# A change to a kernel

A Trainium2 kernel in raw Bass. Each change is traced through the code before it is run; then its result is given, and at the end why.

## The inputs

From the reference program:

~~~python
kernel_name = 'mk_conv_seq_d2_conv_nchw512_25f242'
~~~

The reference program's inputs, by name, type and shape:

~~~text
x: float32 [8, 512, 32, 32]
L0_conv_gamma: float32 [512]
L0_conv_beta: float32 [512]
L0_conv_w_qkv: float32 [1536, 512]
L0_conv_b_qkv: float32 [1536]
L0_conv_w_proj: float32 [512, 512]
L0_conv_b_proj: float32 [512]
L1_conv_gn_gamma: float32 [512]
L1_conv_gn_beta: float32 [512]
L1_conv_q_w: float32 [512, 512]
L1_conv_q_b: float32 [512]
L1_conv_k_w: float32 [512, 512]
L1_conv_k_b: float32 [512]
L1_conv_v_w: float32 [512, 512]
L1_conv_v_b: float32 [512]
L1_conv_proj_w: float32 [512, 512]
L1_conv_proj_b: float32 [512]
~~~

## The kernel

This version passes the check below. Parts that the changes do not touch are left out, as marked.

~~~python
from contextlib import ExitStack
import concourse.bass as bass
from concourse import mybir
ALU = mybir.AluOpType
ACT = mybir.ActivationFunctionType
AX = mybir.AxisListType
F32 = mybir.dt.float32
F32R = mybir.dt.float32r
P = 128
B, C, N = 8, 512, 1024
HEADS, GROUPS = 8, 32
HD = C // HEADS
KT = C // P
MT = N // P
HALF = 512
NH = N // HALF
PAIRS = HEADS // 2
BLK = 2 * MT
GRP = HALF // P
SCALE0 = float(HD) ** -0.5
SCALE1 = float(C) ** -0.5
EPS0, EPS1 = 1e-5, 1e-6
LOWEST = -3.4028234e38
S_PRE = 4 + 2
S_PAIR = BLK + 2 + KT
S_POST = S_PRE + (PAIRS - 1) * S_PAIR + BLK + KT
S_BATCH = S_POST + KT + MT // 2 + MT
T_PAIR = 2 * BLK
T_POST = PAIRS * T_PAIR
T_BATCH = T_POST + 2 + 2 * MT
# ... lines 31 to 33 left out
O_BATCH = O_PV1 + NH * KT
M_BATCH = PAIRS * BLK + MT
R_BATCH = 4 * PAIRS + NH
G_BATCH = 4 * PAIRS
E_PAIR = 5
E_K1 = 4 + (PAIRS - 1) * E_PAIR + 1
E_V1 = E_K1 + KT
E_BATCH = E_V1 + MT // 2
GN_STEPS = NH * KT + 4
assert S_BATCH % 2 == 0 and S_PAIR % 2 == 0 and S_POST % 2 == 0 and T_BATCH % 2 == 0 and O_BATCH % 2 == 0
def attention_blocks(nc, x, wq0, wk0, wv0, wp0, bq0, bk0, bv0, bp0, g0, be0,
                     wq1, wk1, wv1, wp1, bq1, bk1, bv1, bp1, g1, be1, ident, gmean, out):
    with ExitStack() as ctx:
        def sb(name, shape, dt=F32):
            return ctx.enter_context(nc.sbuf_tensor(name, shape, dt))
        def sem(name):
            return ctx.enter_context(nc.semaphore(name))
        def dram(name, shape):
            return nc.dram_tensor(name, shape, F32, kind="Internal").ap()
        WQK_D = dram("wqk_split", [PAIRS + 1, P, 2 * KT * 2 * P])
        WV_D = dram("wv_split", [P, 2 * KT * C])
        WP_D = dram("wp_split", [PAIRS, P, 2 * C])
        M1_D = dram("m1_split", [P, 2 * KT * C])
        M2_D = dram("m2_split", [P, 2 * KT * C])
        R_D = dram("inverse_sums", [2, GRP, P])
        base = (nc.sbuf_base + 31) // 32 * 32
        sb("arena", [P, 3 * KT * N])
        def at(name, shape, k, dt=F32):
            return nc.alloc_sbuf_tensor_at(name, shape, dt, offset=base + 4 * k)
        xin = at("xin", [P, KT, N], 0)
# ... lines 64 to 69 left out
        kq = sb("kq", [P, 8, N], F32R)
        pt = sb("pt", [P, 2 * MT * HALF], F32R)
        pr = sb("pr", [P, 2, N])
        vp = sb("vp", [P, MT, 4 * HD], F32R)
        wqk = sb("wqk", [P, 2, KT, 2 * P], F32R)
# ... lines 75 to 78 left out
        osum = sb("osum", [P, HALF])
# ... lines 80 to 86 left out
        bst = sb("bst", [P, KT, NH, 6])
        mv = sb("mv", [P, KT, 2])
        gs = sb("gs", [P, 8, KT])
        expo = sb("expo", [P, KT])
        nmax = sb("nmax", [P, 4])
        rmax = sb("rmax", [P, 4])
        pspare = sb("pspare", [P, 1])
        spare = sb("spare", [P, 8])
        rsum = sb("rsum", [P, 2, GRP])
        rinv = sb("rinv", [P, 2, GRP])
        rb = sb("rb", [P, 2, HALF])
        sps = [ctx.enter_context(nc.psum_tensor(f"sps{i}", [P, N], F32)) for i in range(2)]
        tps = [ctx.enter_context(nc.psum_tensor(f"tps{i}", [P, HALF], F32)) for i in range(2)]
        ops = [ctx.enter_context(nc.psum_tensor(f"ops{i}", [P, HALF], F32)) for i in range(2)]
        BQ0, BK0, BV0, BP0, G0, BE0, BQ1, BK1, BV1, BP1, G1, BE1 = range(12)
        KB1, TWC, BO0, BO1 = range(4)
        ptv = pt[:].rearrange("p (l m n) -> p l m n", l=2, m=MT)
        wbig = [pt[:, i * 2 * KT * C:(i + 1) * 2 * KT * C].rearrange("p (l k n) -> p l k n", l=2, k=KT)
                for i in range(2)]
        wv = kq[:, 0:4, :].rearrange("p a n -> p (a n)").rearrange("p (l k n) -> p l k n", l=2, k=KT)
        pts = [[ptv[:, 0], ptv[:, 1]], [pb_hi[:], pb_lo[:]]]
        vpx = vp[:].rearrange("p m (x d) -> p m x d", x=4)
        v32x = v32[:].rearrange("p m (q e d) -> p m q e d", q=PAIRS, e=2)
        wqkf = wqk[:].rearrange("p l k n -> p (l k n)").bitcast(F32)
        wpf = wp[:].rearrange("p l n -> p (l n)").bitcast(F32)
        wvf = kq[:, 0:4, :].rearrange("p a n -> p (a n)").bitcast(F32)
        LOW, HIGH = slice(0, HD), slice(HD, P)
        own = (LOW, HIGH)
        other = (HIGH, LOW)
        s_ready = [sem("s_ready0"), sem("s_ready1")]
        s_free = [sem("s_free0"), sem("s_free1")]
        t_ready = [sem("t_ready0"), sem("t_ready1")]
        t_done = sem("t_done")
        hi_done = sem("hi_done")
        o_ready = [sem("o_ready0"), sem("o_ready1")]
        o_done = sem("o_done")
        raw_max = sem("raw_max")
        maxed = sem("maxed")
        inv_done = sem("inv_done")
        r_mid = sem("r_mid")
        r_in = sem("r_in")
        o_moved = sem("o_moved")
        o_mul = sem("o_mul")
        o_hi = sem("o_hi")
        o_split = sem("o_split")
        o_scaled = sem("o_scaled")
        ev_hi = sem("ev_hi")
        first_head = sem("first_head")
        k_dup = sem("k_dup")
        vp_done = sem("vp_done")
# ... lines 137 to 145 left out
        wqk_in = sem("wqk_in")
        wp_in = sem("wp_in")
        wv_in = sem("wv_in")
# ... lines 149 to 157 left out
        p_one = sem("p_one")
        def s_unit(b, u):
            return u % 2, b * (S_BATCH // 2) + u // 2
        def s_pair(b, p, j):
            return j % 2, b * (S_BATCH // 2) + p * (S_PAIR // 2) + (S_PRE + j) // 2
        def o_unit(b, u):
            return u % 2, b * (O_BATCH // 2) + 1 + u // 2
        def o_count(b, u):
            return b * O_BATCH + 2 + u + 1 + 2
# ... lines 167 to 172 left out
        def _(sp):
# ... lines 174 to 202 left out
            sp.dma_start(xin[:], x[0]).then_inc(x_in, 16)
            sp.dma_start(wvf, WV_D).then_inc(wv_in, 16)
            sp.dma_start(wqkf, WQK_D[0]).then_inc(wqk_in, 16)
            sp.dma_start(wpf, WP_D[0]).then_inc(wp_in, 16)
            sp.wait_ge(x_in, 16)
            sp.dma_start(y[:], xin[:]).then_inc(y_in, 16)
            def spread_inverse(c, slot):
                sp.wait_ge(inv_done, c + 1)
                sp.dma_start(R_D[slot].rearrange("g p -> p g"), rinv[:, slot, :],
                             allow_slow_non_contiguous=True).then_inc(r_mid, 16)
                sp.wait_ge(r_mid, 16 * (c + 1))
                src = R_D[slot].rearrange("g p -> (g p)").rearrange("(a n) -> a n", a=1)
                sp.dma_start(rb[:, slot, :], src.broadcast_to([P, HALF])).then_inc(r_in, 16)
            def after_qk(k_unit, q_unit, weights, q_too):
                sp.wait_ge(s_free[k_unit[0]], k_unit[1] + 2)
                for t in range(2, 6):
                    if t == 5 and q_too:
                        sp.wait_ge(s_free[q_unit[0]], q_unit[1] + 2)
                    a, z = own[t % 2], other[t % 2]
                    sp.dma_start(kq[z, t, :].bitcast(F32), kq[a, t, :].bitcast(F32)).then_inc(k_dup, 16)
                sp.wait_ge(s_ready[q_unit[0]], q_unit[1] + 1)
                sp.dma_start(wqkf, weights).then_inc(wqk_in, 16)
            with sp.Fori(0, B) as b:
                following = sp.snap((b + 1) % B)
                after_qk(s_unit(b, 4), s_unit(b, 5), WQK_D[1], True)
                with sp.Fori(0, PAIRS - 1) as p:
                    for g in range(4):
                        spread_inverse(b * R_BATCH + p * 4 + g, g % 2)
                    after_qk(s_pair(b, p, BLK + 2), s_pair(b, p, BLK + 3), WQK_D[p + 2], False)
                    proj = s_pair(b, p, BLK + 1 + KT)
                    sp.wait_ge(s_ready[proj[0]], proj[1] + 1)
                    sp.dma_start(wpf, WP_D[p + 1]).then_inc(wp_in, 16)
                for g in range(4):
                    spread_inverse(b * R_BATCH + 4 * (PAIRS - 1) + g, g % 2)
                pv = o_unit(b, O_GN1 - 2)
                sp.wait_ge(o_ready[pv[0]], pv[1] + 1)
                sp.dma_start(pt[:, 0:2 * KT * C].bitcast(F32), M1_D).then_inc(m_in, 16)
                sp.dma_start(pt[:, 2 * KT * C:].bitcast(F32), M2_D).then_inc(m_in, 16)
                pv = o_unit(b, O_GN1 - 1)
                sp.wait_ge(y_in, b * 16 + 16)
                sp.wait_ge(o_ready[pv[0]], pv[1] + 1)
                sp.dma_start(xin[:], x[bass.ds(following, 1)].rearrange("b p k n -> (b p) k n")).then_inc(x_in, 16)
                proj = s_unit(b, S_POST - 1)
                sp.wait_ge(s_ready[proj[0]], proj[1] + 1)
                sp.dma_start(wpf, WP_D[0]).then_inc(wp_in, 16)
                for h in range(NH):
                    spread_inverse(b * R_BATCH + 4 * PAIRS + h, h)
                    for c in range(KT):
                        sp.wait_ge(o_done, o_count(b, O_PV1 + h * KT + c))
                        cols = slice(h * HALF, (h + 1) * HALF)
                        sp.dma_start(out[b, :, c, cols], y[:, c, cols]).then_inc(y_out, 16)
                    if h == 0:
                        unit = s_unit(b, S_BATCH - 1)
                        sp.wait_ge(s_ready[unit[0]], unit[1] + 1)
                        sp.dma_start(wvf, WV_D).then_inc(wv_in, 16)
                sp.wait_ge(x_in, b * 16 + 32)
                sp.wait_ge(y_out, b * (16 * KT * NH) + 16 * KT * NH)
                sp.dma_start(y[:], xin[:]).then_inc(y_in, 16)
            sp.wait_ge(y_in, 16 * (B + 1))
            sp.wait_ge(wv_in, 16 * (B + 1))
            sp.wait_ge(x_in, 16 * (B + 1))
            sp.wait_ge(wqk_in, 16 * (B * PAIRS + 1))
            sp.wait_ge(wp_in, 16 * (B * PAIRS + 1))
        @block.tensor
        def _(pe):
            mm = nc.tensor.matmul
            def by_vector(dst, w, col):
                for c in range(KT):
                    for k in range(KT):
                        ins = mm(dst[:, c:c + 1], w[:, k, c * P:(c + 1) * P], vec[:, col, k:k + 1],
                                 start=k == 0, stop=k == KT - 1)
                return ins
            def product():
                for c in range(KT):
                    for k in range(KT):
                        ins = mm(sps[c // 2][:, c % 2 * HALF:(c % 2 + 1) * HALF], xin[:, k, c * P:(c + 1) * P],
                                 y[:, k, 0:C], start=k == 0, stop=k == KT - 1)
                    ins.then_inc(p_mm, 1)
# ... lines 281 to 288 left out
            for k in range(KT):
                last = mm(ops[1][:, 2 * KT:2 * KT + 1], ones[:], bb[:, k:k + 1], start=k == 0, stop=k == KT - 1)
            last.then_inc(p_mm, 1)
            product()
            pe.wait_ge(p_in, loaded[5])
# ... lines 294 to 299 left out
            def s_take(unit):
                pe.wait_ge(s_free[unit[0]], unit[1] + 1)
                return sps[unit[0]]
            def split_mm(dst, left, right):
                n = len(left)
                for k in range(n):
                    for i, (a, w) in enumerate(((0, 0), (0, 1), (1, 0))):
                        ins = mm(dst, left[k][a], right[k][w], start=k == 0 and i == 0,
                                 stop=k == n - 1 and i == 2)
                return ins
            def cut(t, lo, hi):
                return [[t[:, l, k, lo:hi] for l in range(2)] for k in range(KT)]
            def gn_matmul(b, which, u, i):
                bank, n = o_unit(b, u + i)
                pe.wait_ge(o_done, o_count(b, u + i) - 2)
                pe.wait_ge(gn_stat, b * (2 * (KT + 1)) + which * (KT + 1) + KT + i)
                src = mv[:, :, 0] if i == 0 else gs[:, 1, :]
                mm(ops[bank][:, 0:KT], gm[:], src, start=True, stop=True).then_inc(o_ready[bank], 1)
            def two_halves(unit, left, right, arrival=None):
                dst = s_take(unit)
                for k in range(KT):
                    if arrival is not None:
                        pe.wait_ge(gn_lo, arrival + k + 1)
                    for h in range(2):
                        for i, (a, w) in enumerate(((0, 0), (0, 1), (1, 0))):
                            last = mm(dst[:, h * HALF:(h + 1) * HALF], left(h, k, a), right(h, k, w),
                                      start=k == 0 and i == 0, stop=k == KT - 1 and i == 2)
                last.then_inc(s_ready[unit[0]], 1)
            def v_units(b, first, w, arrival=None):
                for m in range(0, MT, 2):
                    two_halves(s_unit(b, first + m // 2), lambda h, k, a: xn[:, a, k, (m + h) * P:(m + h + 1) * P],
                               lambda h, k, l: w[:, l, k, :], arrival if m == 0 else None)
            def channel_unit(unit, w, lo, arrival=None):
                two_halves(unit, lambda h, k, a: w[:, a, k, lo:lo + P],
                           lambda h, k, l: xn[:, l, k, h * HALF:(h + 1) * HALF], arrival)
            def scores0(unit, i):
                head, m = i // MT, i % MT
                dst = s_take(unit)
                for h in range(NH):
                    for l in range(2):
                        last = mm(dst[:, h * HALF:(h + 1) * HALF], kq[:, head, m * P:(m + 1) * P],
                                  kq[:, 2 + 2 * l + head, h * HALF:(h + 1) * HALF], start=l == 0, stop=l == 1)
                last.then_inc(s_ready[unit[0]], 1)
            def transposes(t, unit, i):
                pe.wait_ge(s_free[unit[0]], unit[1] + 2)
                for h in range(2):
                    pe.wait_ge(t_done, t + h + 1)
                    for j in range(4):
                        last = nc.tensor.transpose(tps[h][:, j * P:(j + 1) * P],
                                                   pr[:, i % 2, (4 * h + j) * P:(4 * h + j + 1) * P], idn[:])
                    last.then_inc(t_ready[h], 1)
            def pv0(b, p, g):
                if g == 0:
                    pe.wait_ge(vp_done, b * PAIRS + p + 1)
                pe.wait_ge(o_done, b * O_BATCH + p * 4 + (2 + g + 1))
                pe.wait_ge(t_done, b * T_BATCH + p * T_PAIR + (2 * GRP * (g + 1) + 2))
                head = g // 2
                for m in range(MT):
                    for l in range(2):
                        last = mm(ops[g % 2][:], vp[:, m, head * P:(head + 1) * P], pts[g % 2][l][:, m, :],
                                  start=m == 0 and l == 0, stop=m == MT - 1 and l == 1)
                last.then_inc(o_ready[g % 2], 1)
            def projection(b, p, h, units):
                pe.wait_ge(o_split, b * G_BATCH + p * 4 + (h + 3 + 1))
                for j, unit in enumerate(units):
                    dst = s_take(unit)
                    for c in range(2):
                        t = 2 * j + c
                        last = split_mm(dst[:, c * HALF:(c + 1) * HALF],
                                        [[wp[:, l, t * P:(t + 1) * P] for l in range(2)]],
                                        [[kq[:, 6 + l, h * HALF:(h + 1) * HALF] for l in range(2)]])
                    last.then_inc(s_ready[unit[0]], 1)
            def pair(b, p, unit_of, more):
                pe.wait_ge(k_dup, b * (64 * PAIRS) + p * 64 + 64)
                scores0(unit_of(0), 0)
                scores0(unit_of(1), 1)
                for i in range(BLK):
                    if i + 2 < BLK:
                        scores0(unit_of(i + 2), i + 2)
                    if i and i % GRP == 0:
                        pv0(b, p, i // GRP - 1)
                    transposes(b * T_BATCH + p * T_PAIR + 2 * i, unit_of(i), i)
                pe.wait_ge(wp_in, b * (16 * PAIRS) + p * 16 + 16)
                projection(b, p, 0, (unit_of(BLK), unit_of(BLK + 1)))
                pv0(b, p, 3)
                if more:
                    pe.wait_ge(wqk_in, b * (16 * PAIRS) + p * 16 + 32)
                    channel_unit(unit_of(BLK + 2), wqk, P)
                    channel_unit(unit_of(BLK + 3), wqk, 0)
                at = BLK + (4 if more else 2)
                projection(b, p, 1, (unit_of(at), unit_of(at + 1)))
            gn_matmul(0, 0, -2, 0)
            gn_matmul(0, 0, -2, 1)
            with pe.Fori(0, B) as b:
                pe.wait_ge(wv_in, b * 16 + 16)
                v_units(b, 0, wv, b * (2 * KT))
                pe.wait_ge(wqk_in, b * (16 * PAIRS) + 16)
                channel_unit(s_unit(b, 4), wqk, P)
                channel_unit(s_unit(b, 5), wqk, 0)
                with pe.Fori(0, PAIRS - 1) as p:
                    pair(b, p, lambda j: s_pair(b, p, j), True)
                pair(b, PAIRS - 1, lambda j: s_unit(b, S_PRE + (PAIRS - 1) * S_PAIR + j), False)
                gn_matmul(b, 1, O_GN1, 0)
                gn_matmul(b, 1, O_GN1, 1)
                pe.wait_ge(m_in, b * 32 + 32)
                for c in range(KT):
                    channel_unit(s_unit(b, S_POST + c), wbig[0], c * P, b * (2 * KT) + KT if c == 0 else None)
                for h in range(NH):
                    pe.wait_ge(t_done, b * T_BATCH + (T_POST + h + 1))
                    split_mm(tps[h][:], cut(tw, 0, P), cut(xn, h * HALF, (h + 1) * HALF)).then_inc(t_ready[h], 1)
                v_units(b, S_POST + KT, wbig[1])
                def scores1(i):
                    unit = s_unit(b, S_POST + KT + MT // 2 + i)
                    dst = s_take(unit)
                    for h in range(NH):
                        last = split_mm(dst[:, h * HALF:(h + 1) * HALF], cut(xn, i * P, (i + 1) * P),
                                        [[kq[:, l * KT + k, h * HALF:(h + 1) * HALF] for l in range(2)]
                                         for k in range(KT)])
                    last.then_inc(s_ready[unit[0]], 1)
                def pv1(h):
                    pe.wait_ge(t_done, b * T_BATCH + (T_POST + 2 + 2 * GRP * (h + 1) + 2))
                    for c in range(KT):
                        bank, n = o_unit(b, O_PV1 + h * KT + c)
                        pe.wait_ge(o_done, o_count(b, O_PV1 + h * KT + c) - 2)
                        split_mm(ops[bank][:],
                                 [[v[:, m, l * C + c * P:l * C + (c + 1) * P] for l in range(2)] for m in range(MT)],
                                 [[ptv[:, l, m, :] for l in range(2)] for m in range(MT)]).then_inc(o_ready[bank], 1)
                scores1(0)
                scores1(1)
# ... lines 429 to 439 left out
        def _(act):
            def hi_of(dst, src, bias, sem, scale=1.0):
                nc.scalar.activation(dst, src, ACT.Identity, bias=bias, scale=scale).then_inc(sem, 1)
            def group_norm(b, src, which):
                act.wait_ge(gn_coef, b * 2 + (which + 1))
                for k in range(KT):
                    hi_of(xn[:, 0, k, :], src[:, k, :], gs[:, 3, k:k + 1], gn_hi, gs[:, 6, k:k + 1])
            def filled(unit):
                act.wait_ge(s_ready[unit[0]], unit[1] + 1)
                return sps[unit[0]]
            def exp(i, m, unit, free):
                act.wait_ge(maxed, m + 1)
                if free is not None:
                    act.wait_ge(t_ready[1], free)
                nc.scalar.activation(pr[:, i % 2, :], sps[unit[0]][:], ACT.Exp, bias=nmax[:, i % 4:i % 4 + 1],
                                     accum_out=rsum[:, i // GRP % 2, i % GRP:i % GRP + 1]).then_inc(s_free[unit[0]], 1)
            def p_hi(t, i, buf):
                for h in range(2):
                    act.wait_ge(t_ready[h], t + 1)
                    dst = pts[buf][0][:, 4 * h:4 * h + 4, i % GRP * P:(i % GRP + 1) * P]
                    nc.scalar.activation(dst, tps[h][:].rearrange("p (m n) -> p m n", m=4),
                                         ACT.Identity, bias=0.0).then_inc(hi_done, 1)
            def move(b, p, g):
                e = g // 2
                act.wait_ge(o_ready[g % 2], b * (O_BATCH // 2) + p * 2 + (1 + g // 2 + 1))
                act.wait_ge(o_done, b * O_BATCH + p * 4 + (2 + g + 2))
                nc.scalar.activation(otmp[own[e], :], ops[g % 2][other[e], :], ACT.Identity,
                                     bias=0.0).then_inc(o_moved, 1)
            def v_hi(p):
                src = v32x[:, :, p] if isinstance(p, int) else v32[:, :, bass.ds(p * 2 * HD, 2 * HD)].rearrange(
                    "p m (e d) -> p m e d", e=2)
                nc.scalar.activation(vpx[:, :, 0::3, :], src, ACT.Identity, bias=0.0).then_inc(ev_hi, 1)
            def qk_hi(unit, slot, col, p):
                src = filled(unit)
                for e in range(2):
                    bias = vec[own[e], col, p:p + 1] if isinstance(p, int) else vec[own[e], col, bass.ds(p, 1)]
                    hi_of(kq[own[e], slot + e, :], src[own[e], :], bias, ev_hi)
            def pair(b, p, unit_of, more):
                tn = b * (T_BATCH // 2) + p * BLK
                m = b * M_BATCH + p * BLK
                exp(0, m, unit_of(0), None)
                exp(1, m + 1, unit_of(1), None)
                for i in range(BLK):
                    g = i // GRP
                    if i % GRP == 0:
                        act.wait_ge(o_ready[g % 2], b * (O_BATCH // 2) + p * 2 + (1 + g // 2))
                    if i == GRP:
                        act.wait_ge(y_in, b * 16 + 16)
                    p_hi(tn + i, i, g % 2)
                    if i + 2 < BLK:
                        exp(i + 2, m + i + 2, unit_of(i + 2), tn + i + 1)
                    if i and i % GRP == 0:
                        move(b, p, g - 1)
                move(b, p, 3)
                if more:
                    v_hi(p + 1)
                    qk_hi(unit_of(BLK + 2), 2, BK0, p + 1)
                    qk_hi(unit_of(BLK + 3), 0, BQ0, p + 1)
            act.wait_ge(x_in, 16)
            group_norm(0, xin, 0)
            with act.Fori(0, B) as b:
                for u in range(MT // 2):
                    unit = s_unit(b, u)
                    src = filled(unit)
                    nc.scalar.activation(v32[:, 2 * u:2 * u + 2, :], src[:].rearrange("p (m c) -> p m c", m=2),
                                         ACT.Identity, bias=0.0).then_inc(s_free[unit[0]], 1)
                qk_hi(s_unit(b, 4), 2, BK0, 0)
                qk_hi(s_unit(b, 5), 0, BQ0, 0)
                for u in range(2, 4):
                    unit = s_unit(b, u)
                    act.wait_ge(s_free[unit[0]], unit[1] + 2)
                v_hi(0)
                with act.Fori(0, PAIRS - 1) as p:
                    pair(b, p, lambda j: s_pair(b, p, j), True)
                pair(b, PAIRS - 1, lambda j: s_unit(b, S_PRE + (PAIRS - 1) * S_PAIR + j), False)
# ... lines 515 to 526 left out
                for i in range(MT):
                    if i == GRP:
                        bank, n = o_unit(b, O_PV1 + KT - 1)
                        act.wait_ge(o_ready[bank], n + 1)
                    p_hi(tn + i, i, 0)
                    if i + 2 < MT:
# ... lines 533 to 535 left out
        def _(dve):
# ... lines 537 to 539 left out
            for n, s in enumerate((s_free[0], s_free[1], t_done, t_done, o_done, o_done)):
                op.memset(spare[:, n:n + 1], 0.0).then_inc(s, 1)
            dve.wait_ge(c_in, 16 * 14)
            dve.wait_ge(p_one, 2)
# ... lines 544 to 581 left out
            def filled(unit):
                dve.wait_ge(s_ready[unit[0]], unit[1] + 1)
                return sps[unit[0]]
            def gn_stats(src, k, h):
                op.bn_stats(bst[:, k, h, :], src[:, k, h * HALF:(h + 1) * HALF]).then_inc(gn_step, 1)
            def gn_mean(b, which):
                dve.wait_ge(gn_step, b * (2 * GN_STEPS) + (which * GN_STEPS + NH * KT))
                op.memset(spare[:, 6:7], 0.0)
                for k in range(KT):
                    op.bn_aggr(mv[:, k, :], bst[:, k, :, :].rearrange("p h s -> p (h s)")).then_inc(gn_stat, 1)
            def gn_deviation(b, which, u):
                step0 = b * (2 * GN_STEPS) + (which * GN_STEPS + NH * KT)
                dve.wait_ge(gn_stat, b * (2 * (KT + 1)) + (which * (KT + 1) + KT))
                bank, n = o_unit(b, u)
                dve.wait_ge(o_ready[bank], n + 1)
                op.tensor_tensor(gs[:, 0, :], mv[:, :, 0], ops[bank][:, 0:KT], ALU.subtract).then_inc(gn_step, 1)
                op.tensor_copy(gs[:, 2, :], ops[bank][:, 0:KT]).then_inc(o_done, 1)
                dve.wait_ge(gn_step, step0 + 1)
                op.tensor_tensor(gs[:, 4, :], gs[:, 0, :], gs[:, 0, :], ALU.mult).then_inc(gn_step, 1)
                dve.wait_ge(gn_step, step0 + 2)
                op.tensor_tensor(gs[:, 1, :], gs[:, 4, :], mv[:, :, 1], ALU.add).then_inc(gn_stat, 1)
            def gn_variance(b, u, eps):
                bank, n = o_unit(b, u + 1)
                dve.wait_ge(o_ready[bank], n + 1)
                op.tensor_scalar(gs[:, 5, :], ops[bank][:, 0:KT], eps, None, ALU.add).then_inc(o_done, 1)
            def gn_coefficients(b, which, u, gamma, beta):
                step0 = b * (2 * GN_STEPS) + (which * GN_STEPS + NH * KT)
                dve.wait_ge(gn_pow, b * 2 + (which + 1))
                op.tensor_tensor(gs[:, 6, :], gs[:, 7, :], vec[:, gamma, :], ALU.mult).then_inc(gn_step, 1)
                dve.wait_ge(o_done, o_count(b, u))
                dve.wait_ge(gn_step, step0 + 3)
                op.tensor_tensor(gs[:, 4, :], gs[:, 2, :], gs[:, 6, :], ALU.mult).then_inc(gn_step, 1)
                dve.wait_ge(gn_step, step0 + 4)
                op.tensor_tensor(gs[:, 3, :], vec[:, beta, :], gs[:, 4, :], ALU.subtract).then_inc(gn_coef, 1)
                dve.wait_ge(gn_coef, b * 2 + (which + 1))
            def gn_apply(b, which, src, k):
                done = b * (2 * KT) + (which * KT + k)
                if k >= 2:
                    dve.wait_ge(gn_lo, done - 1)
                op.tensor_scalar(pr[:, k % 2, :], src[:, k, :], gs[:, 6, k:k + 1], gs[:, 3, k:k + 1],
                                 ALU.mult, ALU.add).then_inc(gn_val, 1)
                dve.wait_ge(gn_val, done + 1)
                dve.wait_ge(gn_hi, done + 1)
                op.tensor_tensor(xn[:, 1, k, :], pr[:, k % 2, :], xn[:, 0, k, :].bitcast(F32),
                                 ALU.subtract).then_inc(gn_lo, 1)
            def lo_of(dst, src, bias, hi, sem):
                op.scalar_tensor_tensor(out=dst, in0=src, scalar=bias, in1=hi.bitcast(F32), op0=ALU.add,
                                        op1=ALU.subtract).then_inc(sem, 1)
            def vec_of(col, e, p):
                return vec[own[e], col, p:p + 1] if isinstance(p, int) else vec[own[e], col, bass.ds(p, 1)]
            def k_lo(unit, e0, p):
                src = filled(unit)
                for e in range(2):
                    dve.wait_ge(ev_hi, e0 + e + 1)
                    lo_of(kq[own[e], 4 + e, :], src[own[e], :], vec_of(BK0, e, p), kq[own[e], 2 + e, :],
                          s_free[unit[0]] if e else first_head)
            def q_lo(unit, e0, p):
                src = filled(unit)
                for e in range(2):
                    dve.wait_ge(ev_hi, e0 + e + 1)
                    lo_of(kq[other[e], e, :], src[own[e], :], vec_of(BQ0, e, p), kq[own[e], e, :],
                          s_free[unit[0]] if e else first_head)
            def v_lo(e0, p):
                src = v32x[:, :, p] if isinstance(p, int) else v32[:, :, bass.ds(p * 2 * HD, 2 * HD)].rearrange(
                    "p m (e d) -> p m e d", e=2)
                dve.wait_ge(ev_hi, e0 + 1)
                op.tensor_tensor(vpx[:, :, 1:3, :], src, vpx[:, :, 0::3, :].bitcast(F32),
                                 ALU.subtract).then_inc(vp_done, 1)
            def row_max(unit, m, i):
                src = filled(unit)
                op.tensor_reduce(out=nmax[:, i % 4:i % 4 + 1], in_=src[:], axis=AX.X, op=ALU.max,
                                 negate=True).then_inc(maxed, 1)
            def p_lo_part(m, i, buf):
                for h in range(2):
                    dve.wait_ge(hi_done, m * 2 + h + 1)
                    cols = slice(i % GRP * P, (i % GRP + 1) * P)
                    hi, lo = (t[:, 4 * h:4 * h + 4, cols] for t in pts[buf])
                    op.tensor_tensor(lo, tps[h][:].rearrange("p (m n) -> p m n", m=4), hi.bitcast(F32),
                                     ALU.subtract).then_inc(t_done, 1)
            def inverse(unit, i):
                dve.wait_ge(s_free[unit[0]], unit[1] + 2)
                slot = i // GRP % 2
                op.reciprocal(rinv[:, slot, :], rsum[:, slot, :]).then_inc(inv_done, 1)
            def joined(b, p, g):
                e = g // 2
                c = b * G_BATCH + p * 4 + g
                dve.wait_ge(o_moved, c + 1)
                dve.wait_ge(o_split, c + 1)
                op.tensor_tensor(osum[own[e], :], ops[g % 2][own[e], :], otmp[own[e], :], ALU.add).then_inc(o_done, 1)
            def add_projection(b, h, units, last):
                cols = slice(h * HALF, (h + 1) * HALF)
                for j, unit in enumerate(units):
                    src = filled(unit)
                    if not last:
                        two = y[:, 2 * j:2 * j + 2, cols]
                        op.tensor_tensor(two, src[:].rearrange("p (c n) -> p c n", c=2), two,
                                         ALU.add).then_inc(s_free[unit[0]], 1)
                        continue
                    for c in range(2):
                        t = 2 * j + c
                        op.scalar_tensor_tensor(out=y[:, t, cols], in0=src[:, c * HALF:(c + 1) * HALF],
                                                scalar=der[:, BO0, t:t + 1], in1=y[:, t, cols], op0=ALU.add,
                                                op1=ALU.add).then_inc(s_free[unit[0]] if c else first_head, 1)
                    dve.wait_ge(s_free[unit[0]], unit[1] + 2)
                    for c in range(2):
                        gn_stats(y, 2 * j + c, h)
            def pair(b, p, unit_of, more):
                m = b * M_BATCH + p * BLK
                row_max(unit_of(0), m, 0)
                row_max(unit_of(1), m + 1, 1)
                for i in range(BLK):
                    if i + 2 < BLK:
                        row_max(unit_of(i + 2), m + i + 2, i + 2)
                    if i > 1 and i % GRP == 1:
                        joined(b, p, i // GRP - 1)
                    if i % GRP == GRP - 1:
                        inverse(unit_of(i), i)
                    p_lo_part(m + i, i, i // GRP % 2)
                dve.wait_ge(y_in, b * 16 + 16)
                add_projection(b, 0, (unit_of(BLK), unit_of(BLK + 1)), not more)
                joined(b, p, 3)
                if more:
                    e0 = b * E_BATCH + p * E_PAIR + E_PAIR
                    v_lo(e0, p + 1)
                    k_lo(unit_of(BLK + 2), e0 + 1, p + 1)
                    q_lo(unit_of(BLK + 3), e0 + 3, p + 1)
                at = BLK + (4 if more else 2)
                add_projection(b, 1, (unit_of(at), unit_of(at + 1)), not more)
            dve.wait_ge(x_in, 16)
            for k in range(KT):
                for h in range(NH):
                    gn_stats(xin, k, h)
            gn_mean(0, 0)
            gn_deviation(0, 0, -2)
            gn_variance(0, -2, EPS0)
            gn_coefficients(0, 0, -2, G0, BE0)
            for k in range(KT):
                gn_apply(0, 0, xin, k)
            with dve.Fori(0, B) as b:
                k_lo(s_unit(b, 4), b * E_BATCH, 0)
                q_lo(s_unit(b, 5), b * E_BATCH + 2, 0)
                v_lo(b * E_BATCH + 4, 0)
                with dve.Fori(0, PAIRS - 1) as p:
                    pair(b, p, lambda j: s_pair(b, p, j), True)
                pair(b, PAIRS - 1, lambda j: s_unit(b, S_PRE + (PAIRS - 1) * S_PAIR + j), False)
                gn_mean(b, 1)
                gn_deviation(b, 1, O_GN1)
# ... lines 729 to 732 left out
                for c in range(KT):
                    unit = s_unit(b, S_POST + c)
                    src = filled(unit)
                    dve.wait_ge(ev_hi, b * E_BATCH + (E_K1 + c + 1))
                    lo_of(kq[:, KT + c, :], src[:], der[:, KB1, c:c + 1], kq[:, c, :], s_free[unit[0]])
                for h in range(NH):
                    dve.wait_ge(t_ready[h], b * (T_BATCH // 2) + (T_POST // 2 + 1))
                    op.tensor_scalar(trow[:, h * HALF:(h + 1) * HALF], tps[h][:], t0[:], None, ALU.add).then_inc(t_done, 1)
                for u in range(MT // 2):
                    unit = s_unit(b, S_POST + KT + u)
                    src = filled(unit)
                    dve.wait_ge(ev_hi, b * E_BATCH + (E_V1 + u + 1))
                    op.tensor_tensor(v[:, 2 * u:2 * u + 2, C:], src[:].rearrange("p (m c) -> p m c", m=2),
                                     v[:, 2 * u:2 * u + 2, 0:C].bitcast(F32), ALU.subtract).then_inc(s_free[unit[0]], 1)
                dve.wait_ge(t_done, b * T_BATCH + (T_POST + 2 + 2))
                m = b * M_BATCH + PAIRS * BLK
                def row_max1(i):
                    unit = s_unit(b, S_POST + KT + MT // 2 + i)
                    src = filled(unit)
                    op.memset(spare[:, 7:8], 0.0)
                    op.tensor_tensor_reduce(out=src[:], in0=src[:], in1=trow[:], scale=1.0, scalar=LOWEST,
                                            op0=ALU.add, op1=ALU.max,
                                            accum_out=rmax[:, i % 4:i % 4 + 1]).then_inc(raw_max, 1)
                    dve.wait_ge(raw_max, b * MT + i + 1)
                    op.tensor_scalar(nmax[:, i % 4:i % 4 + 1], rmax[:, i % 4:i % 4 + 1], -1.0, None,
                                     ALU.mult).then_inc(maxed, 1)
                def residual(h, c):
                    if c == 0:
                        dve.wait_ge(r_in, b * (16 * R_BATCH) + 16 * (4 * PAIRS + h + 1))
                    u = O_PV1 + h * KT + c
                    bank, n = o_unit(b, u)
                    cols = slice(h * HALF, (h + 1) * HALF)
                    dve.wait_ge(o_ready[bank], n + 1)
                    op.tensor_tensor(osum[:], ops[bank][:], rb[:, h, :], ALU.mult).then_inc(o_scaled, 1)
                    dve.wait_ge(o_scaled, b * (NH * KT) + (h * KT + c + 1))
                    op.scalar_tensor_tensor(out=y[:, c, cols], in0=osum[:], scalar=der[:, BO1, c:c + 1],
                                            in1=y[:, c, cols], op0=ALU.add, op1=ALU.add).then_inc(o_done, 1)
                    dve.wait_ge(o_done, o_count(b, u))
                row_max1(0)
                row_max1(1)
                for i in range(MT):
                    if i + 2 < MT:
                        row_max1(i + 2)
                    if i == 1:
                        dve.wait_ge(x_in, b * 16 + 32)
# ... lines 778 to 803 left out
        def _(pool):
            op = nc.gpsimd
            def group_norm(b, u):
                pool.wait_ge(o_done, o_count(b, u + 1))
                op.tensor_tensor(gs[:, 7, :], gs[:, 5, :], expo[:], ALU.pow).then_inc(gn_pow, 1)
            def pair(b, p):
                for g in range(4):
                    c = b * G_BATCH + p * 4 + g
                    w = own[g // 2]
                    cols = slice(g % 2 * HALF, (g % 2 + 1) * HALF)
                    pool.wait_ge(o_done, b * O_BATCH + p * 4 + (2 + g + 3))
                    pool.wait_ge(r_in, b * (16 * R_BATCH) + p * 64 + 16 * (g + 1))
                    op.tensor_tensor(kq[w, 6, cols], osum[w, :], rb[w, g % 2, :], ALU.mult).then_inc(o_hi, 1)
                    pool.wait_ge(o_hi, c + 1)
                    op.tensor_tensor(osum[w, :], osum[w, :], rb[w, g % 2, :], ALU.mult).then_inc(o_mul, 1)
                    pool.wait_ge(o_mul, c + 1)
                    op.tensor_tensor(kq[w, 7, cols], osum[w, :], kq[w, 6, cols].bitcast(F32),
                                     ALU.subtract).then_inc(o_split, 1)
            pool.wait_ge(p_one, 2)
            op.memset(pspare[:], 0.0).then_inc(o_split, 1)
            group_norm(0, -2)
            with pool.Fori(0, B) as b:
                with pool.Fori(0, PAIRS) as p:
                    pair(b, p)
                group_norm(b, O_GN1)
                group_norm(b, O_GN0)
    return nc
def kernel(**inputs):
# ... lines 832 to 835 left out
    def arr(name):
        return _np.asarray(inputs[name])
    def column(a):
        return _np.ascontiguousarray(a.reshape(-1, P).T)
# ... lines 840 to 852 left out
    for name, a in given.items():
        a = _np.ascontiguousarray(a)
        arrays[f"in_{name}"] = a
        args[name] = nc.dram_tensor(f"in_{name}", a.shape, _mybir.dt.from_np(a.dtype), kind="ExternalInput").ap()
    args["out"] = nc.dram_tensor("out_x", (B, P, KT, N), _mybir.dt.float32, kind="ExternalOutput").ap()
# ... lines 858 to 862 left out
~~~

## The check

Each version is built for the chip and then run in the instruction-level simulator with its race detector on. The run must end, and the outputs must be finite and agree with the reference within bounds. A version can fail by a data race, a semaphore race, a deadlock, NaN or inf, wrong values, a read of memory that it has not written, or a refusal by the build. The simulator fills memory that was never written with NaN and refuses most reads of bytes that still belong to an earlier tile.

## Change 1, to the kernel above

~~~diff
--- before.py
+++ after.py
@@ -21,7 +21,7 @@
 SCALE1 = float(C) ** -0.5
 EPS0, EPS1 = 1e-5, 1e-6
 LOWEST = -3.4028234e38
-S_PRE = 4 + 2
+S_PRE = 2 + MT // 2
 S_PAIR = BLK + 2 + KT
 S_POST = S_PRE + (PAIRS - 1) * S_PAIR + BLK + KT
 S_BATCH = S_POST + KT + MT // 2 + MT
@@ -90,7 +90,7 @@
         expo = sb("expo", [P, KT])
         nmax = sb("nmax", [P, 4])
         rmax = sb("rmax", [P, 4])
-        pspare = sb("pspare", [P, 1])
+        pspare = sb("pspare", [P, 3])
         spare = sb("spare", [P, 8])
         rsum = sb("rsum", [P, 2, GRP])
         rinv = sb("rinv", [P, 2, GRP])
@@ -103,13 +103,12 @@
         ptv = pt[:].rearrange("p (l m n) -> p l m n", l=2, m=MT)
         wbig = [pt[:, i * 2 * KT * C:(i + 1) * 2 * KT * C].rearrange("p (l k n) -> p l k n", l=2, k=KT)
                 for i in range(2)]
-        wv = kq[:, 0:4, :].rearrange("p a n -> p (a n)").rearrange("p (l k n) -> p l k n", l=2, k=KT)
         pts = [[ptv[:, 0], ptv[:, 1]], [pb_hi[:], pb_lo[:]]]
         vpx = vp[:].rearrange("p m (x d) -> p m x d", x=4)
         v32x = v32[:].rearrange("p m (q e d) -> p m q e d", q=PAIRS, e=2)
         wqkf = wqk[:].rearrange("p l k n -> p (l k n)").bitcast(F32)
         wpf = wp[:].rearrange("p l n -> p (l n)").bitcast(F32)
-        wvf = kq[:, 0:4, :].rearrange("p a n -> p (a n)").bitcast(F32)
+        wvf = pt[:, 0:2 * KT * C].bitcast(F32)
         LOW, HIGH = slice(0, HD), slice(HD, P)
         own = (LOW, HIGH)
         other = (HIGH, LOW)
@@ -126,7 +125,7 @@
         r_mid = sem("r_mid")
         r_in = sem("r_in")
         o_moved = sem("o_moved")
-        o_mul = sem("o_mul")
+        rb_free = sem("rb_free")
         o_hi = sem("o_hi")
         o_split = sem("o_split")
         o_scaled = sem("o_scaled")
@@ -207,28 +206,27 @@
             sp.wait_ge(x_in, 16)
             sp.dma_start(y[:], xin[:]).then_inc(y_in, 16)
             def spread_inverse(c, slot):
+                sp.wait_ge(rb_free, c + 1)
                 sp.wait_ge(inv_done, c + 1)
                 sp.dma_start(R_D[slot].rearrange("g p -> p g"), rinv[:, slot, :],
                              allow_slow_non_contiguous=True).then_inc(r_mid, 16)
                 sp.wait_ge(r_mid, 16 * (c + 1))
                 src = R_D[slot].rearrange("g p -> (g p)").rearrange("(a n) -> a n", a=1)
                 sp.dma_start(rb[:, slot, :], src.broadcast_to([P, HALF])).then_inc(r_in, 16)
-            def after_qk(k_unit, q_unit, weights, q_too):
+            def after_qk(k_unit, q_unit, weights):
                 sp.wait_ge(s_free[k_unit[0]], k_unit[1] + 2)
                 for t in range(2, 6):
-                    if t == 5 and q_too:
-                        sp.wait_ge(s_free[q_unit[0]], q_unit[1] + 2)
                     a, z = own[t % 2], other[t % 2]
                     sp.dma_start(kq[z, t, :].bitcast(F32), kq[a, t, :].bitcast(F32)).then_inc(k_dup, 16)
                 sp.wait_ge(s_ready[q_unit[0]], q_unit[1] + 1)
                 sp.dma_start(wqkf, weights).then_inc(wqk_in, 16)
             with sp.Fori(0, B) as b:
                 following = sp.snap((b + 1) % B)
-                after_qk(s_unit(b, 4), s_unit(b, 5), WQK_D[1], True)
+                after_qk(s_unit(b, 0), s_unit(b, 1), WQK_D[1])
                 with sp.Fori(0, PAIRS - 1) as p:
                     for g in range(4):
                         spread_inverse(b * R_BATCH + p * 4 + g, g % 2)
-                    after_qk(s_pair(b, p, BLK + 2), s_pair(b, p, BLK + 3), WQK_D[p + 2], False)
+                    after_qk(s_pair(b, p, BLK), s_pair(b, p, BLK + 1), WQK_D[p + 2])
                     proj = s_pair(b, p, BLK + 1 + KT)
                     sp.wait_ge(s_ready[proj[0]], proj[1] + 1)
                     sp.dma_start(wpf, WP_D[p + 1]).then_inc(wp_in, 16)
@@ -248,13 +246,13 @@
                 for h in range(NH):
                     spread_inverse(b * R_BATCH + 4 * PAIRS + h, h)
                     for c in range(KT):
+                        if h == NH - 1 and c == KT - 1:
+                            bank, n = o_unit(b, O_BATCH - 1)
+                            sp.wait_ge(o_ready[bank], n + 1)
+                            sp.dma_start(wvf, WV_D).then_inc(wv_in, 16)
                         sp.wait_ge(o_done, o_count(b, O_PV1 + h * KT + c))
                         cols = slice(h * HALF, (h + 1) * HALF)
                         sp.dma_start(out[b, :, c, cols], y[:, c, cols]).then_inc(y_out, 16)
-                    if h == 0:
-                        unit = s_unit(b, S_BATCH - 1)
-                        sp.wait_ge(s_ready[unit[0]], unit[1] + 1)
-                        sp.dma_start(wvf, WV_D).then_inc(wv_in, 16)
                 sp.wait_ge(x_in, b * 16 + 32)
                 sp.wait_ge(y_out, b * (16 * KT * NH) + 16 * KT * NH)
                 sp.dma_start(y[:], xin[:]).then_inc(y_in, 16)
@@ -348,17 +346,19 @@
                         last = nc.tensor.transpose(tps[h][:, j * P:(j + 1) * P],
                                                    pr[:, i % 2, (4 * h + j) * P:(4 * h + j + 1) * P], idn[:])
                     last.then_inc(t_ready[h], 1)
-            def pv0(b, p, g):
-                if g == 0:
-                    pe.wait_ge(vp_done, b * PAIRS + p + 1)
-                pe.wait_ge(o_done, b * O_BATCH + p * 4 + (2 + g + 1))
-                pe.wait_ge(t_done, b * T_BATCH + p * T_PAIR + (2 * GRP * (g + 1) + 2))
+            def pv0(b, p, g, tiles):
+                if tiles[0] == 0:
+                    if g == 0:
+                        pe.wait_ge(vp_done, b * PAIRS + p + 1)
+                    pe.wait_ge(o_done, b * O_BATCH + p * 4 + (2 + g + 1))
+                    pe.wait_ge(t_done, b * T_BATCH + p * T_PAIR + (2 * GRP * (g + 1) + 2))
                 head = g // 2
-                for m in range(MT):
+                for m in tiles:
                     for l in range(2):
                         last = mm(ops[g % 2][:], vp[:, m, head * P:(head + 1) * P], pts[g % 2][l][:, m, :],
                                   start=m == 0 and l == 0, stop=m == MT - 1 and l == 1)
-                last.then_inc(o_ready[g % 2], 1)
+                if tiles[-1] == MT - 1:
+                    last.then_inc(o_ready[g % 2], 1)
             def projection(b, p, h, units):
                 pe.wait_ge(o_split, b * G_BATCH + p * 4 + (h + 3 + 1))
                 for j, unit in enumerate(units):
@@ -376,26 +376,29 @@
                 for i in range(BLK):
                     if i + 2 < BLK:
                         scores0(unit_of(i + 2), i + 2)
-                    if i and i % GRP == 0:
-                        pv0(b, p, i // GRP - 1)
                     transposes(b * T_BATCH + p * T_PAIR + 2 * i, unit_of(i), i)
-                pe.wait_ge(wp_in, b * (16 * PAIRS) + p * 16 + 16)
-                projection(b, p, 0, (unit_of(BLK), unit_of(BLK + 1)))
-                pv0(b, p, 3)
+                    if i >= GRP:
+                        share = MT // GRP
+                        pv0(b, p, i // GRP - 1, range(i % GRP * share, (i % GRP + 1) * share))
+                at = BLK
                 if more:
                     pe.wait_ge(wqk_in, b * (16 * PAIRS) + p * 16 + 32)
-                    channel_unit(unit_of(BLK + 2), wqk, P)
-                    channel_unit(unit_of(BLK + 3), wqk, 0)
-                at = BLK + (4 if more else 2)
-                projection(b, p, 1, (unit_of(at), unit_of(at + 1)))
+                    channel_unit(unit_of(BLK), wqk, P)
+                pv0(b, p, 3, range(MT))
+                if more:
+                    channel_unit(unit_of(BLK + 1), wqk, 0)
+                    at += 2
+                pe.wait_ge(wp_in, b * (16 * PAIRS) + p * 16 + 16)
+                projection(b, p, 0, (unit_of(at), unit_of(at + 1)))
+                projection(b, p, 1, (unit_of(at + 2), unit_of(at + 3)))
             gn_matmul(0, 0, -2, 0)
             gn_matmul(0, 0, -2, 1)
             with pe.Fori(0, B) as b:
+                pe.wait_ge(wqk_in, b * (16 * PAIRS) + 16)
+                channel_unit(s_unit(b, 0), wqk, P, b * (2 * KT))
+                channel_unit(s_unit(b, 1), wqk, 0)
                 pe.wait_ge(wv_in, b * 16 + 16)
-                v_units(b, 0, wv, b * (2 * KT))
-                pe.wait_ge(wqk_in, b * (16 * PAIRS) + 16)
-                channel_unit(s_unit(b, 4), wqk, P)
-                channel_unit(s_unit(b, 5), wqk, 0)
+                v_units(b, 2, wbig[0])
                 with pe.Fori(0, PAIRS - 1) as p:
                     pair(b, p, lambda j: s_pair(b, p, j), True)
                 pair(b, PAIRS - 1, lambda j: s_unit(b, S_PRE + (PAIRS - 1) * S_PAIR + j), False)
@@ -488,24 +491,26 @@
                     p_hi(tn + i, i, g % 2)
                     if i + 2 < BLK:
                         exp(i + 2, m + i + 2, unit_of(i + 2), tn + i + 1)
-                    if i and i % GRP == 0:
-                        move(b, p, g - 1)
+                    if i >= 2 * GRP and i % GRP == 0:
+                        move(b, p, g - 2)
+                move(b, p, 2)
+                if more:
+                    qk_hi(unit_of(BLK), 2, BK0, p + 1)
                 move(b, p, 3)
                 if more:
                     v_hi(p + 1)
-                    qk_hi(unit_of(BLK + 2), 2, BK0, p + 1)
-                    qk_hi(unit_of(BLK + 3), 0, BQ0, p + 1)
+                    qk_hi(unit_of(BLK + 1), 0, BQ0, p + 1)
             act.wait_ge(x_in, 16)
             group_norm(0, xin, 0)
             with act.Fori(0, B) as b:
+                qk_hi(s_unit(b, 0), 2, BK0, 0)
+                qk_hi(s_unit(b, 1), 0, BQ0, 0)
                 for u in range(MT // 2):
-                    unit = s_unit(b, u)
+                    unit = s_unit(b, 2 + u)
                     src = filled(unit)
                     nc.scalar.activation(v32[:, 2 * u:2 * u + 2, :], src[:].rearrange("p (m c) -> p m c", m=2),
                                          ACT.Identity, bias=0.0).then_inc(s_free[unit[0]], 1)
-                qk_hi(s_unit(b, 4), 2, BK0, 0)
-                qk_hi(s_unit(b, 5), 0, BQ0, 0)
-                for u in range(2, 4):
+                for u in range(S_PRE - 2, S_PRE):
                     unit = s_unit(b, u)
                     act.wait_ge(s_free[unit[0]], unit[1] + 2)
                 v_hi(0)
@@ -658,7 +663,9 @@
                     hi, lo = (t[:, 4 * h:4 * h + 4, cols] for t in pts[buf])
                     op.tensor_tensor(lo, tps[h][:].rearrange("p (m n) -> p m n", m=4), hi.bitcast(F32),
                                      ALU.subtract).then_inc(t_done, 1)
-            def inverse(unit, i):
+            def inverse(unit, i, sent=None):
+                if sent is not None:
+                    dve.wait_ge(r_mid, sent)
                 dve.wait_ge(s_free[unit[0]], unit[1] + 2)
                 slot = i // GRP % 2
                 op.reciprocal(rinv[:, slot, :], rsum[:, slot, :]).then_inc(inv_done, 1)
@@ -692,21 +699,25 @@
                 for i in range(BLK):
                     if i + 2 < BLK:
                         row_max(unit_of(i + 2), m + i + 2, i + 2)
-                    if i > 1 and i % GRP == 1:
-                        joined(b, p, i // GRP - 1)
+                    if i > 2 * GRP and i % GRP == 1:
+                        joined(b, p, i // GRP - 2)
                     if i % GRP == GRP - 1:
-                        inverse(unit_of(i), i)
+                        g = i // GRP
+                        inverse(unit_of(i), i, b * (16 * R_BATCH) + p * 64 + 16 * (g - 1) if g >= 2 else None)
                     p_lo_part(m + i, i, i // GRP % 2)
                 dve.wait_ge(y_in, b * 16 + 16)
-                add_projection(b, 0, (unit_of(BLK), unit_of(BLK + 1)), not more)
+                e0 = b * E_BATCH + p * E_PAIR + E_PAIR
+                joined(b, p, 2)
+                if more:
+                    k_lo(unit_of(BLK), e0, p + 1)
                 joined(b, p, 3)
+                at = BLK
                 if more:
-                    e0 = b * E_BATCH + p * E_PAIR + E_PAIR
-                    v_lo(e0, p + 1)
-                    k_lo(unit_of(BLK + 2), e0 + 1, p + 1)
-                    q_lo(unit_of(BLK + 3), e0 + 3, p + 1)
-                at = BLK + (4 if more else 2)
-                add_projection(b, 1, (unit_of(at), unit_of(at + 1)), not more)
+                    v_lo(e0 + 2, p + 1)
+                    q_lo(unit_of(BLK + 1), e0 + 3, p + 1)
+                    at += 2
+                add_projection(b, 0, (unit_of(at), unit_of(at + 1)), not more)
+                add_projection(b, 1, (unit_of(at + 2), unit_of(at + 3)), not more)
             dve.wait_ge(x_in, 16)
             for k in range(KT):
                 for h in range(NH):
@@ -718,8 +729,8 @@
             for k in range(KT):
                 gn_apply(0, 0, xin, k)
             with dve.Fori(0, B) as b:
-                k_lo(s_unit(b, 4), b * E_BATCH, 0)
-                q_lo(s_unit(b, 5), b * E_BATCH + 2, 0)
+                k_lo(s_unit(b, 0), b * E_BATCH, 0)
+                q_lo(s_unit(b, 1), b * E_BATCH + 2, 0)
                 v_lo(b * E_BATCH + 4, 0)
                 with dve.Fori(0, PAIRS - 1) as p:
                     pair(b, p, lambda j: s_pair(b, p, j), True)
@@ -768,6 +779,8 @@
                     op.scalar_tensor_tensor(out=y[:, c, cols], in0=osum[:], scalar=der[:, BO1, c:c + 1],
                                             in1=y[:, c, cols], op0=ALU.add, op1=ALU.add).then_inc(o_done, 1)
                     dve.wait_ge(o_done, o_count(b, u))
+                    if c == KT - 1:
+                        op.memset(spare[:, 0:1], 0.0).then_inc(rb_free, 1)
                 row_max1(0)
                 row_max1(1)
                 for i in range(MT):
@@ -815,12 +828,13 @@
                     pool.wait_ge(r_in, b * (16 * R_BATCH) + p * 64 + 16 * (g + 1))
                     op.tensor_tensor(kq[w, 6, cols], osum[w, :], rb[w, g % 2, :], ALU.mult).then_inc(o_hi, 1)
                     pool.wait_ge(o_hi, c + 1)
-                    op.tensor_tensor(osum[w, :], osum[w, :], rb[w, g % 2, :], ALU.mult).then_inc(o_mul, 1)
-                    pool.wait_ge(o_mul, c + 1)
+                    op.tensor_tensor(osum[w, :], osum[w, :], rb[w, g % 2, :], ALU.mult).then_inc(rb_free, 1)
+                    pool.wait_ge(rb_free, b * R_BATCH + p * 4 + (g + 3))
                     op.tensor_tensor(kq[w, 7, cols], osum[w, :], kq[w, 6, cols].bitcast(F32),
                                      ALU.subtract).then_inc(o_split, 1)
             pool.wait_ge(p_one, 2)
-            op.memset(pspare[:], 0.0).then_inc(o_split, 1)
+            for n, s in enumerate((o_split, rb_free, rb_free)):
+                op.memset(pspare[:, n:n + 1], 0.0).then_inc(s, 1)
             group_norm(0, -2)
             with pool.Fori(0, B) as b:
                 with pool.Fori(0, PAIRS) as p:
~~~

### Trace

1. Hunks in order.
 - `S_PRE` is respelled; `pspare` grows to [P,3].
 - `wv` is dropped; `wvf` moves from `kq[:, 0:4]` to `pt[:, 0:4096]`.
 - `o_mul` becomes `rb_free`. `spread_inverse` waits on it.
 - `after_qk` loses `q_too`; its units become 0/1 and BLK/BLK+1.
 - The WV reload moves to h=1, c=3.
 - PE: `pv0` is split into tile shares, projections go last, K and Q come before V.
 - ACT: `move`, `qk_hi` and `v_hi` are reordered.
 - DVE: `inverse` gains an `r_mid` wait, `joined` is one group later, the tail is reordered, and `residual` adds a memset with `rb_free`.
 - Pool: `rb_free` increments and two initial ones.

2. Constants. MT=8, GRP=4, BLK=16, so `S_PRE` = 2+4 = 6 as before. S_PAIR=22, R_BATCH=18. `pspare` adds 8 bytes of data. Each new `pspare` memset writes its own column.

3. Batch-start units: K=0, Q=1, V=2..5. `v_units(b, 2, wbig[0])` gives 2,3,4,5, and ACT uses `s_unit(b, 2 + u)`, the same. Units 0 and 1 are freed by DVE on e=1, 2..5 by ACT. PE's `s_take` orders successive increments of one bank. ACT waits for its own frees of units 4 and 5 before `v_hi(0)`, so all v32 writes are complete.

4. Does dropping `q_too` leave Q unguarded? `scores0` reads `kq[:, head]`, written by `qk_hi` and `q_lo`. At batch start PE takes unit 3 only with `s_free[1]` past unit 1, and that increment is the last op of `q_lo`. In a pair, Q is BLK+1 and PE takes BLK+3 afterwards, in the projection. Both takes come before the next `scores0`. The K copies are still awaited through `k_dup` >= 64(p+1). At batch start the Q guard moved from `k_dup` to `s_take`.

5. `ev_hi` order. Batch start on ACT: K 1,2, Q 3,4, V 5; DVE uses offsets 0, 2, 4. In a pair ACT issues K, then V, then Q; DVE uses `e0`, `e0 + 2`, `e0 + 3`. The counts match.

6. `pt` as WV home. The reload waits `o_ready` of unit O_BATCH-1, the last `pv1`, and PE matmuls complete in program order, so all reads of `ptv` are finished. The writers of `ptv` were awaited by PE through `t_done`, and DVE had awaited `hi_done`. After the load PE waits `wv_in` >= 16b+16 and runs V. The next writer is `p_hi` at i=0, which waits `t_ready` from a transpose behind the V matmuls. M1 arrives after unit O_GN1-2, the g=2 `pv0` reading `pt`; g=3 reads `pb`. The layout "l k n" equals `wbig[0]`.

7. `kq` at the batch turn: `scores1` reads all eight slots. The K unit of the next batch is behind it on PE, and ACT and DVE write kq only after `filled`. `channel_unit` with `arrival` waits `gn_lo` per k, and DVE waits `gn_hi` before each `gn_lo`. Both halves of xn are covered.

8. `pv0` shares: share=2. For i=4..7, tiles (0,1),(2,3),(4,5),(6,7) serve g=0; i=8..11 g=1; i=12..15 g=2; g=3 is whole. `start` fires only at m=0, and nothing else writes that ops bank between shares. Buffer reuse: ACT at i=8 waits `o_ready[0]` >= 2p+2, given at the end of PE's i=7. At i=12 it waits `o_ready[1]` >= 2p+2, given at i=11. At i=12 `pv0` needs `o_done` for g=0, which DVE's i=9 gives.

9. Is there a cycle? DVE i=9 `joined(0)` waits `move(0)`, which on ACT follows `p_hi(8)` and `exp(10)`; `row_max(10)` is in DVE's i=8. DVE i=13 `joined(1)` waits `move(1)` after `exp(14)`; `row_max(14)` is at i=12. It also needs Pool unit 0, fed by spread 0 and `joined(0)`. None waits forward.

10. Tail. DVE `joined(2)` needs `move(2)`, from PE's i=15, and Pool unit 1. K: PE `channel_unit(BLK)` needs `wqk_in` 32 for b=0, p=0, which the first `after_qk` brings. PE `pv0(3)` needs `joined(1)` and `t_done` through i=15, both earlier on DVE. `move(3)` needs `joined(2)`. `joined(3)` needs Pool unit 2, hence spread 2, which SP issues before `after_qk`. `v_hi(p + 1)` overwrites vp only after `move(3)` saw the last `pv0`. Projections need `o_split` for units 2 and 3, then reach BLK+5 (or BLK+3 in the last pair). SP's wp unit BLK+1+KT = BLK+5 agrees. No cycle.

11. `rb_free`. It starts at 2. Spread c waits c+1, so Pool units through c-2 are finished: exactly the previous user of that slot of rb and `R_D`. Pool's own wait, 18b+4p+g+3, is its own increment. In the post phase c=18b+16 waits 18b+17, Pool unit 14 of the batch (slot 0). c=18b+17 waits 18b+18, unit 15. Next batch c=18(b+1) waits 18(b+1)+1, DVE's h=0 memset; the following one waits h=1. 16+2 = 18 per batch.

12. Could the two incrementing engines meet each other's waits? DVE's increments follow `o_done` of `residual`, which depends on PE projections that waited for Pool's last `o_split`. Pool's next increment waits `o_done` from a later `joined`. The orders alternate strictly. The memset column `spare[:, 0:1]` is read by nobody shown.

13. `rinv` reuse. g=2 waits `r_mid` 64p+16, spread 0; g=3 waits 64p+32, spread 1. For g=0 of the next pair, `joined(3)` had waited Pool unit 2, whose `r_in` follows spread 2. For g=1, `add_projection(b, 1)` is filled only after PE saw Pool unit 3. Spread 1 needs nothing from DVE's i=15, so the added wait cannot hang.

14. Does `r_in` mix two transfers? The Trainium skill's DMA page warns that two in-flight DMAs sharing a semaphore can meet a partial count. Spread c+1 is held by `inv_done`, `rb_free` and its own `r_mid` wait, but not directly by `r_in` of c. For g=2, `rb_free` implies `r_in` of g=0 only. Any exposure here predates the change, which narrows it; it is at most a residual risk, not a new access.

15. Pool `kq` slots 6,7: pair p+1 unit 0 needs its `joined(0)`, after DVE consumed both projections, so PE's reads are complete. Bank sharing: `k_lo` waits for each half's `ev_hi`, leaving ACT and DVE on different quadrants.

16. Left-out lines: the prelude (174-202, 281-288) may use `pt` before the first `wvf` load, and `inverse` calls in 778-803 use the default argument. Neither can be settled here.

17. Weighing. No fault follows from the printed lines. The riskiest new access is the WV DMA into `pt`, closed by `sp.wait_ge(o_ready[bank], n + 1)` and, on the write-back side, by `t_ready`. Next is the Q guard, closed by `s_take` of unit 3. Residual risk lies in the prelude and in `r_in`. The forecast is a pass.

Verdict before the run: it passes the check (chance of passing: 83 in 100).

### Result

The version passed the check.

## Why change 1 passed

A near version failed with a data race:

~~~text
RaceCondition: Single-core race (core 0)
WRITE(rinv) without proper synchronization with prior op READ(rinv) that updates r_mid to 16, but this WRITE only waited on r_mid >= 0. The prior op is SDMA packets on HWDGE queue of SP (qSPDynamicHW) engines 0,1,2,3,4,5,6,7,8,9,10,11,12,13,14,15 (#66 on engine 0).
Prior Instruction I-164 :  SP DMACopy wait:S[inv_done]>=R[SP_tmp_161] out=[dt.float32@inverse_sums_set:[[1, 128], [128, 4], [1, 1]]] in=[dt.float32@rinv_set:[[8, 128], [1, 4], [1, 1]]] queue=qSPDynamicHW mode=Copy oob_is_err=True cce_op=AluOpType.bypass single_packet=False ant_dge_precooked=True  update:S[r_mid]+=16
[cut]
~~~

From that version to this one (the hunks that bear on the fault; 5 others are left out):

~~~diff
--- before.py
+++ after.py
@@ -663,5 +664,7 @@
                     op.tensor_tensor(lo, tps[h][:].rearrange("p (m n) -> p m n", m=4), hi.bitcast(F32),
                                      ALU.subtract).then_inc(t_done, 1)
-            def inverse(unit, i):
+            def inverse(unit, i, sent=None):
+                if sent is not None:
+                    dve.wait_ge(r_mid, sent)
                 dve.wait_ge(s_free[unit[0]], unit[1] + 2)
                 slot = i // GRP % 2
@@ -700,5 +703,6 @@
                         joined(b, p, i // GRP - 2)
                     if i % GRP == GRP - 1:
-                        inverse(unit_of(i), i)
+                        g = i // GRP
+                        inverse(unit_of(i), i, b * (16 * R_BATCH) + p * 64 + 16 * (g - 1) if g >= 2 else None)
                     p_lo_part(m + i, i, i // GRP % 2)
                 dve.wait_ge(y_in, b * 16 + 16)
~~~

The easiest place to break is the two-slot `rinv`. SP's first DMA in `spread_inverse` reads `rinv[:, slot, :]` and increments `r_mid`; two groups later DVE's `op.reciprocal(rinv[:, slot, :], ...)` overwrites that slot.

Before the change, DVE's i=9 ran `joined` for g=1. Its `dve.wait_ge(o_split, c + 1)` meant Pool unit 0 was finished, and so was the read of spread 0. That stood ahead of the g=2 reciprocal at i=11. The g=3 reciprocal was covered by unit 1 in the same way.

This change runs `joined` one group later. At i=9 it is g=0, whose wait is, in the first pair, already met by Pool's initial increment. At i=13 it proves only unit 0. The cover is gone for g=2 and g=3.

`dve.wait_ge(r_mid, sent)` replaces it, with 16 for g=2 and 32 for g=3 at b=0, p=0. SP waits for each `r_mid` total before the next spread, so these totals mean complete reads.

The near version has the late `joined` without that wait. Its message says WRITE(rinv) against the DMA's READ(rinv), having "only waited on r_mid >= 0". The writing instruction is not printed, but the read that brings `r_mid` to 16 is that of spread 0, on slot 0, and the next write of slot 0 is the g=2 reciprocal; g=3 writes slot 1. The deciding rule, that the overwrite needs a wait on the reader's completion, comes from the message; the skill's DMA page agrees that completion is known only by the full semaphore count.

The trace in hindsight. The forecast was right. Step 13 decided it: `r_mid` 64p+16 and 64p+32 recount correctly, and the g=0 and g=1 cases are closed by Pool units 2 and 3. It did not say that moving `joined` had removed the old cover, and step 17 left this access out of its riskiest ones.

Step 14 is false in "which narrows it": before the change, inverses g=2 and g=3 already followed Pool units 0 and 1 through `joined`, the same units that `rb_free` now proves inside a pair.

The `r_in` doubt itself stays open for the chip; the simulator pass shows only that the checker raises nothing. Step 16 rested on left-out lines, but its default argument for unseen `inverse` calls follows: the diff leaves those lines unchanged, and before it `inverse` took only `unit` and `i`. The pass settles the prelude doubt for the checker.

To carry over. When a change moves a wait-bearing step such as `joined` to a later trip, list each double-buffered slot that its waits protected indirectly, and check that every overwrite still waits for the DMA that reads the slot.
